# Conditioned transformer block: normalisation, attention, gated projection and MLP

A Trainium2 kernel in raw Bass, and a series of changes to it. Each change is traced through the code, then its result is given.

The kernel records one instruction list per engine in a `Lane`; each `put` that signals adds one to that lane's semaphore and returns a token, and `hold` turns tokens into waits. Stage 1 normalises chunks of 512 rows, multiplies them by split high and low weights and stores q, k and v parts in DRAM. Stage 2 walks units of (batch, head group, half): the tensor engine computes the products behind the maxima, scores, value products and denominators in PSUM banks, the scalar engine takes exponentials, the vector engine reduces and normalises, and the pool engine sums probabilities and adds gate bias rows. The output projection follows nine units behind, its last nine tiles form a tail, and stage 3 runs the MLP. Buffers are reused in small rings whose `free` or `_read` lists hold the tokens that the next writer waits for.

## The inputs

The reference program's inputs, by name, type and shape:

~~~text
x: float32 [8, 1024, 512]
cond_1024: float32 [8, 512]
L0_cond_Wqkv: float32 [512, 1536]
L0_cond_bqkv: float32 [1536]
L0_cond_Wproj: float32 [512, 512]
L0_cond_bproj: float32 [512]
L0_cond_W1: float32 [512, 2048]
L0_cond_b1: float32 [2048]
L0_cond_W2: float32 [2048, 512]
L0_cond_b2: float32 [512]
L0_cond_Wt: float32 [512, 3072]
L0_cond_bt: float32 [3072]
L0_cond_g1: float32 [512]
L0_cond_be1: float32 [512]
L0_cond_g2: float32 [512]
L0_cond_be2: float32 [512]
L1_cond_w_proj: float32 [1024, 512]
L1_cond_b_proj: float32 [1024]
L1_cond_rms_weight: float32 [512]
~~~

## The kernel

This version passes the check below. Parts that the changes do not touch are left out, as marked.

~~~python
import numpy as np
from contextlib import ExitStack
import concourse.bass as bass
from concourse import mybir
def build_block(nc, t, out):
    fp32 = mybir.dt.float32
    fp32r = mybir.dt.float32r
    ALU = mybir.AluOpType
    ACT = mybir.ActivationFunctionType
    AX = mybir.AxisListType
    class Lane:
        def __init__(self, done):
            self.done, self.count, self.todo, self.waited = done, 0, [], {}
        def put(self, make, after=(), signal=True):
            self.hold(after)
            if signal:
                self.count += 1
                self.todo.append(lambda e: make(e).then_inc(self.done, 1))
            else:
                self.todo.append(make)
            return (self.done, self.count)
        def hold(self, after):
            for sem, value in after:
                if self.waited.get(sem.name, 0) < value:
                    self.waited[sem.name] = value
                    self.todo.append(lambda e, s=sem, v=value: e.wait_ge(s, v))
        def move(self, dst, src, arrival, after=()):
            self.hold(after)
            arrival.value += 16
            dst, src = (v.bitcast(fp32) if v.dtype == fp32r else v for v in (dst, src))
            self.todo.append(lambda e: e.dma_start(dst, src).then_inc(arrival.sem, 16))
            return (arrival.sem, arrival.value)
        def run(self, engine):
            for make in self.todo:
                make(engine)
    class Arrival:
        def __init__(self, sem):
            self.sem, self.value = sem, 0
    class Ring:
        def __init__(self, buffers):
            self.buffers, self.free, self.turn = buffers, [[] for _ in buffers], 0
        def take(self):
            i = self.turn % len(self.buffers)
            self.turn += 1
            return i, self.buffers[i], self.free[i]
    B, L, D = t["x"].shape
    P = 128
    H, HD = 16, 32
    MLP = t["W1"].shape[1]
    KD = D // P
    KM = MLP // P
    CH = 512
    NCH = L // CH
    TT = CH // P
    NG = H * HD // P
    GH = P // HD
    KT = L // P
    LN_EPS, RMS_EPS, Q_EPS = 1e-5, 1e-6, 1e-5
    SCALE = float(HD) ** -0.5
    ROUND = 12582912.0
    whole = ExitStack()
    with whole:
        def sem(name):
            return whole.enter_context(nc.semaphore(name))
        ALIGN = 32
# ... lines 66 to 86 left out
            def __init__(self, top=False):
                self.ranges, self.top = [], top
            def __call__(self, name, shape, dt=fp32):
                view, span = place(name, shape, dt, self.top)
                self.ranges.append(span)
                return view
            def close(self):
                give_back(self.ranges)
                self.ranges = []
# ... lines 96 to 100 left out
        def arrival(name):
            arrivals.append(Arrival(sem(name)))
            return arrivals[-1]
        def everything():
            return ([(l.done, l.count) for l in lanes if l.count]
                    + [(a.sem, a.value) for a in arrivals if a.value])
        qk_dram = nc.dram_tensor("qk_parts", (B, 2, 2 * D, L), fp32, kind="Internal").ap()
        v_dram = nc.dram_tensor("v_rows", (B, L, D), fp32, kind="Internal").ap()
        x1_dram = nc.dram_tensor("x_after_attention", (B, L, D), fp32, kind="Internal").ap()
        rows_dram = nc.dram_tensor("cond_rows", (6, B, D), fp32, kind="Internal").ap()
        GATE1, GATE1_BIAS, GATE2, GATE2_BIAS, RMS_SCALE, RMS_SHIFT = range(6)
        psum = whole.enter_context(nc.psum_tensor("psum", [P, 8, 512], fp32))
# ... lines 113 to 122 left out
        t_ones = pool.put(lambda e: e.memset(ones[:, :], 1.0))
        def three_pass(dst, terms, after, between=None):
            parts = []
            for lh, ll, rh, rl in terms:
# ... lines 127 to 135 left out
            return token
        def split_weights(raw, hi, lo, after, subtract=None):
            t_hi = act.put(lambda e: e.activation(hi, raw, ACT.Copy), after=after)
            t_lo = (subtract or dve).put(lambda e: e.tensor_tensor(lo, raw, hi.bitcast(fp32), ALU.subtract),
                           after=list(after) + [t_hi])
            return [t_hi, t_lo]
# ... lines 142 to 160 left out
        SIDE_BANK = 2
# ... lines 162 to 165 left out
        RAW = 3 * D // 2
# ... lines 167 to 232 left out
            def col(at):
                return cols[:, at:at + KD].unsqueeze(2).to_broadcast([P, KD, B])
# ... lines 235 to 281 left out
        def next_side():
            while side_work and next(side_work[0], "end") == "end":
                side_work.pop(0)
        WR = t["w_proj"].shape[0] // P
# ... lines 286 to 405 left out
        def normalise(x_tile, xn_tile, st, mo, inv, t_in, after, eps=LN_EPS):
            for i in range(TT):
                t_s = dve.put(lambda e, i=i: e.bn_stats(st[:, i, :], x_tile[:, i, :]),
                              after=t_in + after)
            for i in range(TT):
                t_s2 = dve.put(lambda e, i=i: e.bn_aggr(mo[:, i, :], st[:, i, :]), after=[t_s])
            t_v = dve.put(lambda e: e.tensor_scalar(inv[:, :], mo[:, :, 1], eps, None, ALU.add),
                          after=[t_s2])
            t_v = dve.put(lambda e: e.reciprocal(inv[:, :], inv[:, :]), after=[t_v])
            t_q = act.put(lambda e: e.activation(inv[:, :], inv[:, :], ACT.Sqrt), after=[t_v])
            return [dve.put(lambda e, i=i: e.tensor_scalar(
                xn_tile[:, i, :], x_tile[:, i, :], mo[:, i, 0:1], inv[:, i:i + 1],
                ALU.subtract, ALU.mult), after=[t_q] + after) for i in range(TT)]
        PARTS = 3 * HD
        ROWS = PARTS + 2
        SMAX, ST, PV_BANK, DEN_BANK = (0, 1, 2), (3, 4, 5), 6, 7
# ... lines 422 to 429 left out
        XR = 4
        a_xr = [arrival(f"a_xr{i}") for i in range(XR)]
        a_x1 = [arrival(f"a_x1{i}") for i in range(2)]
        a_g = [arrival(f"a_g{i}") for i in range(2)]
        a_wp2 = arrival("a_wproj")
        N_MAX = GH * TT * NCH
        STEPS = KT // 2
        MAXIMA = (((1, 1, 1, 1), (1, 2, 1, 2)), ((1, 1, 1, 1), (1, 1, 0, 1)),
                  ((1, 1, 0, 1), (1, 1, 0, 1)), ((1, 1, 1, 1), (1, 2, 1, 1)))
        assert sum(sum(x) for step in MAXIMA for x in step) == N_MAX and len(MAXIMA) == STEPS
        LEAD = sum(sum(x) for x in MAXIMA[-1])
        def set_ones_rows(i):
            t_ones_rows.append(pool.put(lambda e: e.memset(
                k_stack[i][PARTS:ROWS, :, :].bitcast(fp32), 1.0)))
            pool.hold([t_ones_rows[i]])
        units = [(b, g, h) for b in range(B) for g in range(NG) for h in range(NCH)]
        NU = len(units)
        PER_B = NG * NCH
        k_free, q_free, vg_free = [[], []], [[], [], []], [[], []]
        t_k, t_q, t_vg, t_m, t_g = {}, {}, {}, {}, {}
        def load_keys(G):
            b, g = divmod(G, NG)
            at = D + g * P
            for n, part in enumerate((0, 1, 0)):
                t_k[G] = sp.move(
                    k_stack[G % 2][n * HD:(n + 1) * HD, :, :],
                    qk_dram[b, part, at:at + P, :].rearrange("(h d) t -> d h t", h=GH),
                    a_k[G % 2], after=k_free[G % 2])
        def load_values(G):
            b, g = divmod(G, NG)
            t_vg[G] = sp.move(
                v_group[G % 2][:, :, :],
                v_dram[b, :, g * P:(g + 1) * P].rearrange("(k p) f -> p k f", p=P),
                a_vg[G % 2], after=vg_free[G % 2])
        def load_q(u):
            b, g, h = units[u]
            for n, part in enumerate((0, 0, 1)):
                t_q[u] = sp.move(
                    q_stack[u % 3][n * HD:(n + 1) * HD, :, :],
                    qk_dram[b, part, g * P:(g + 1) * P, h * CH:(h + 1) * CH]
                    .rearrange("(h d) t -> d h t", h=GH),
                    a_q[u % 3], after=q_free[u % 3])
        gates_read = [[], []]
        def load_gates(b):
            for n, kind in enumerate((GATE1, GATE1_BIAS)):
                t_g[b] = sp.move(gates[b % 2][:, n, :], rows_dram[kind, b].partition_broadcast(P),
                                 a_g[b % 2], after=gates_read[b % 2])
        smax_banks = Ring(list(SMAX))
        st_banks = Ring(list(ST))
        def smax_tile(u, n):
            b, g, _ = units[u]
            G = b * NG + g
            h, rest = divmod(n, TT * NCH)
            i, kh = divmod(rest, NCH)
            i_b, bank, free = smax_banks.take()
            q, k = q_stack[u % 3], k_stack[G % 2]
            t_mm = pe.put(lambda e: e.matmul(
                psum[:, bank, :], q[0:PARTS, h, i * P:(i + 1) * P],
                k[0:PARTS, h, kh * CH:(kh + 1) * CH], start=True, stop=True),
                after=free + [t_k[G], t_q[u]])
            t_r = dve.put(lambda e: e.reduce_max(max_part[:, n:n + 1], psum[:, bank, :], AX.X),
                          after=[t_mm] + max_part_read)
            smax_banks.free[i_b] = [t_r]
            return t_r
        max_part_read, max_q_read, negmax_read, to_send = [], [], [], []
        def gather_max(u, t_last):
            t_c = dve.put(lambda e: e.tensor_reduce(
                max_q[:, :], max_part[:, :].rearrange("p (n k) -> p n k", k=NCH), axis=AX.X,
                op=ALU.max), after=[t_last] + max_q_read)
            max_part_read[:] = [t_c]
            to_send.append((u, t_c))
        def send_max():
            u, t_c = to_send.pop()
            i_b, bank, free = smax_banks.take()
            t_tr = pe.put(lambda e: e.transpose(psum[0:GH * TT, bank, 0:P], max_q[:, :],
                                                ident[:, :]), after=free + [t_c])
            max_q_read[:] = [t_tr]
            t_hi = dve.put(lambda e: e.tensor_scalar(
                negmax_hi[:, :], psum[0:GH * TT, bank, 0:P], -1.0, None, ALU.mult),
                after=[t_tr] + negmax_read)
            t_lo = dve.put(lambda e: e.scalar_tensor_tensor(
                negmax_lo[:, :], psum[0:GH * TT, bank, 0:P], -1.0,
                negmax_hi[:, :].bitcast(fp32), ALU.mult, ALU.subtract), after=[t_hi])
            smax_banks.free[i_b] = [t_lo]
            for n, m in enumerate((negmax_hi, negmax_lo)):
                row = q_stack[u % 3][PARTS + n:PARTS + n + 1, :, :]
                t_m[u] = sp.move(row, m[:, :], a_m[u % 3],
                                 after=[t_hi, t_lo] + q_free[u % 3])
            negmax_read[:] = [t_m[u]]
        maxima_done = []
        def next_maximum():
            u, n = divmod(len(maxima_done), N_MAX)
            if u < NU:
                maxima_done.append(smax_tile(u, n))
                if n == N_MAX - 1:
                    gather_max(u, maxima_done[-1])
        def some_maxima(count):
            for _ in range(count):
                next_maximum()
        x_read = [[], []]
        xn_read = []
        t_xn, t_h = {}, {}
        def load_x(c):
            if c < n_chunks:
                t_x[c] = sp.move(x_bufs[c % 2][:, :, :], x_chunk[c], a_x[c % 2],
                                 after=x_read[c % 2])
        def norm1(c):
            if c < n_chunks:
                t_xn[c] = normalise(x_bufs[c % 2], xn, stats, moments, inv_std, [t_x[c]], xn_read)
                x_read[c % 2] = t_xn[c]
                xn_read[:] = []
# ... lines 541 to 576 left out
        for c in range(n_chunks):
# ... lines 578 to 583 left out
            if c == n_chunks - 2:
# ... lines 585 to 588 left out
                k_stack.append(early("k_stack0", [ROWS, GH, L], fp32r))
                q_stack += [early(f"q_stack{i}", [ROWS, GH, CH], fp32r) for i in range(2)]
                v_group.append(early("v_group0", [P, KT, P]))
                max_part = early("max_part", [P, N_MAX])
                max_q = early("max_q", [P, GH * TT])
                negmax_hi = early("negmax_hi", [GH * TT, P], fp32r)
                negmax_lo = early("negmax_lo", [GH * TT, P], fp32r)
                prob_sum = early("prob_sum", [P, GH, CH])
                wproj_hi = wproj_region("wproj_hi", [P, KD, D], fp32r)
                wproj_lo = wproj_region("wproj_lo", [P, KD, D], fp32r)
# ... lines 599 to 603 left out
                t_raw = sp.move(prob_sum[:, :, :],
                                t["Wproj"].rearrange("(k p) n -> p k n", p=P), a_wp2)
            if last_chunk:
                smax_banks.free[0], smax_banks.free[1] = tr_banks.free
                smax_banks.free[2] = bank_free[SIDE_BANK]
# ... lines 609 to 611 left out
            for j in range(2 * KD):
                i_mm, bank, free = mm_banks.take()
                t_mm = three_pass(psum[:, bank, :], [
                    (wqkv_hi[:, k, j * P:(j + 1) * P], wqkv_lo[:, k, j * P:(j + 1) * P],
                     hi[:, k, :], lo[:, k, :]) for k in range(KD)],
                    after=free + t_h[c] + t_wqkv[(j + 1) * P > RAW],
                    between=next_maximum if last_chunk else None)
                i_o, o, o_free = qk_out.take()
                bias = cols[:, BQK + j:BQK + j + 1]
                t_a = act.put(lambda e, o=o, bank=bank, bias=bias: e.activation(
                    o[:, 0, :], psum[:, bank, :], ACT.Identity, bias=bias),
                    after=[t_mm, t_cols] + o_free)
                t_b = dve.put(lambda e, o=o, bank=bank, bias=bias: e.scalar_tensor_tensor(
                    o[:, 1, :], psum[:, bank, :], bias, o[:, 0, :].bitcast(fp32),
                    ALU.add, ALU.subtract), after=[t_a] + o_free)
                mm_banks.free[i_mm] = [t_b]
                t_st = sp.move(qk_dram[b, :, j * P:(j + 1) * P, half * CH:(half + 1) * CH]
                               .rearrange("s p t -> p s t"), o[:, :, :], a_qk[i_o],
                               after=[t_a, t_b])
# ... lines 631 to 635 left out
                if j not in (1, 2):
                    next_side()
            if last_chunk:
                send_max()
            for i in range(TT):
                i_mm, bank, free = mm_banks.take()
                t_mm = three_pass(psum[:, bank, :], [
                    (hi[:, k, i * P:(i + 1) * P], lo[:, k, i * P:(i + 1) * P],
                     wqkv_hi[:, k, 2 * D:3 * D], wqkv_lo[:, k, 2 * D:3 * D]) for k in range(KD)],
                    after=free,
                    between=next_maximum if last_chunk and len(maxima_done) < N_MAX + LEAD
                    else None)
                i_o, o, o_free = v_out.take()
                t_v = dve.put(lambda e, o=o, bank=bank: e.tensor_tensor(
                    o[:, :], psum[:, bank, :], bv[:, :], ALU.add), after=[t_mm, t_bv] + o_free)
                mm_banks.free[i_mm] = [t_v]
                at = half * CH + i * P
                t_st = sp.move(v_dram[b, at:at + P, :], o[:, :], a_v[i_o], after=[t_v])
                v_out.free[i_o] = [t_st]
            hT.free[i_h] = [t_mm]
        s1_done = everything()
        s1.close()
        for lane in (act, dve, pool, sp):
            lane.hold(s1_done)
        for i in range(len(ST)):
            st_banks.free[i] = mm_banks.free[i]
        s2 = sb = Region()
        k_stack.append(sb("k_stack1", [ROWS, GH, L], fp32r))
        set_ones_rows(1)
        q_stack.append(sb("q_stack2", [ROWS, GH, CH], fp32r))
        v_group.append(sb("v_group1", [P, KT, P]))
        probs = [sb(f"probs{i}", [P, GH, 2, CH]) for i in range(3)]
        project_region = Region(top=True)
        sb = project_region
        attn = [None, None]
        attn[(B - 1) % 2] = sb("attn_last", [P, NG, L])
        attn[B % 2] = s2("attn_other", [P, NG, L])
        attn_hi = [sb(f"attn_hi{i}", [P, NG, P], fp32r) for i in range(2)]
        attn_lo = [sb(f"attn_lo{i}", [P, NG, P], fp32r) for i in range(2)]
        x_res = [sb(f"x_res{i}", [P, D]) for i in range(XR)]
        x1_out = [sb(f"x1_out{i}", [P, D]) for i in range(2)]
        gates = [None, None]
        gates[(B - 1) % 2] = sb("gates_last", [P, 2, D])
        gates[B % 2] = s2("gates_other", [P, 2, D])
        den_inv = sb("den_inv", [P, CH])
        weighted = [sb(f"weighted{i}", [P, CH]) for i in range(2)]
        probs_read = [[], [], []]
        attn_hi_read = [[], []]
        attn_read = [[], []]
        attn_done = {}
        pv_free, den_free = list(mm_banks.free[3]), list(mm_banks.free[4])
        x1_read = [[], []]
        xr_read = [[] for _ in range(XR)]
        t_xr = {}
        def load_x_res(n):
            b, i = divmod(n, KT)
            t_xr[n] = sp.move(x_res[n % XR][:, :], t["x"][b, i * P:(i + 1) * P, :], a_xr[n % XR],
                              after=xr_read[n % XR])
        t_xg = {}
        def add_gated_bias(n):
            b = n // KT
            t_xg[n] = pool.put(lambda e: e.tensor_tensor(
                x_res[n % XR][:, :], x_res[n % XR][:, :], gates[b % 2][:, 1, :], ALU.add),
                after=[t_xr[n], t_g[b]])
        def project(n, ready=None, ring=None):
            b, i = divmod(n, KT)
            src = attn[b % 2]
            cut = slice(i * P, (i + 1) * P)
            hi, lo = attn_hi[n % 2], attn_lo[n % 2]
            read = attn_hi_read[n % 2]
            t_hi = act.put(lambda e: e.activation(hi[:, :, :], src[:, :, cut], ACT.Copy),
                           after=(ready or attn_done[b]) + read)
            t_lo = dve.put(lambda e: e.tensor_tensor(
                lo[:, :, :], src[:, :, cut], hi[:, :, :].bitcast(fp32), ALU.subtract),
                after=[t_hi] + read)
            if i == KT - 1:
                attn_read[b % 2] = [t_hi, t_lo]
            used = []
            def multiply():
                i_b, bank, free = ring.take() if ring else (None, DEN_BANK, den_free)
                t_mm = products(bank, free + [t_hi, t_lo] + t_wproj)
                attn_hi_read[n % 2] = [t_mm]
                used.extend((i_b, bank, t_mm))
            def products(bank, after):
                for k in range(KD):
                    for a, w in ((hi, wproj_hi), (hi, wproj_lo), (lo, wproj_hi)):
                        last = k == KD - 1 and a is lo
                        t_mm = pe.put(lambda e, k=k, a=a, w=w, last=last: e.matmul(
                            psum[:, bank, :], a[:, k, :], w[:, k, :],
                            start=(k == 0 and a is hi and w is wproj_hi), stop=last),
                            after=after, signal=last)
                return t_mm
            def residual():
                i_b, bank, t_mm = used
                o = x1_out[n % 2]
                t_y = dve.put(lambda e: e.tensor_tensor(
                    o[:, :], psum[:, bank, :], gates[b % 2][:, 0, :], ALU.mult),
                    after=[t_mm, t_g[b]] + x1_read[n % 2])
                if ring:
                    ring.free[i_b] = [t_y]
                else:
                    den_free[:] = [t_y]
                t_x1 = dve.put(lambda e: e.tensor_tensor(
                    o[:, :], o[:, :], x_res[n % XR][:, :], ALU.add), after=[t_y, t_xg[n]])
                xr_read[n % XR] = [t_x1]
                if i == KT - 1:
                    gates_read[b % 2] = [t_x1]
                x1_read[n % 2] = [sp.move(x1_dram[b, i * P:(i + 1) * P, :], o[:, :], a_x1[n % 2],
                                          after=[t_x1])]
            return multiply, residual
        def slot(u, s):
            return (u * (KT // 2) + s) % len(probs)
        def value_products(u, s, j):
            b, g, _ = units[u]
            G = b * NG + g
            kt = 2 * s + j
            pb = probs[slot(u, s)]
            for h in range(GH):
                t_pv = pe.put(lambda e, h=h: e.matmul(
                    psum[h * HD:(h + 1) * HD, PV_BANK, :],
                    v_group[G % 2][:, kt, h * HD:(h + 1) * HD], pb[:, h, j, :],
                    start=(kt == 0), stop=(kt == KT - 1)),
                    after=(t_p[u, s] + [t_vg[G]] + pv_free) if h == 0 else (),
                    signal=(h == GH - 1))
            return t_pv
        load_gates(0)
        SUMMED = STEPS - 1
        LAST = KT // 2 - 1
        PROJ_LAG = PER_B + 1
        t_weighted, t_den = {}, {}
        weighted_read = [[], []]
        def sum_probs(u, s, t_p):
            pb = probs[slot(u, s)]
            if s == 0:
                t_sum = pool.put(lambda e: e.tensor_tensor(
                    prob_sum[:, :, :], pb[:, :, 0, :], pb[:, :, 1, :], ALU.add),
                    after=t_p + prob_sum_read)
            else:
                for j in range(2):
                    t_sum = pool.put(lambda e, j=j: e.tensor_tensor(
                        prob_sum[:, :, :], prob_sum[:, :, :], pb[:, :, j, :], ALU.add),
                        after=t_p + t_summed)
                    t_summed[:] = [t_sum]
            t_summed[:] = [t_sum]
        t_summed = []
        def denominators(u, n, last):
            term = prob_sum[:, :, :] if last else probs[slot(u, LAST)][:, :, n, :]
            for h in range(GH):
                t = pe.put(lambda e, h=h: e.matmul(
                    psum[h * HD:(h + 1) * HD, DEN_BANK, :], ones[:, :], term[:, h, :],
                    start=(n == 0), stop=last),
                    after=(t_summed if last else ()) or [t_ones] + den_free,
                    signal=(h == GH - 1))
            t_den[u] = t
            if last:
                prob_sum_read[:] = [t]
            else:
                probs_read[slot(u, LAST)] = probs_read[slot(u, LAST)] + [t]
        def normalise_attention(u):
            b, g, half = units[u]
            pieces = 4
            for n in range(pieces):
                cut = slice(n * CH // pieces, (n + 1) * CH // pieces)
                t_i = dve.put(lambda e, cut=cut: e.reciprocal(
                    den_inv[:, cut], psum[:, DEN_BANK, cut]), after=[t_den[u]] + den_inv_read)
                if n == pieces - 1:
                    den_free[:] = [t_i]
                yield
            t_n = dve.put(lambda e: e.tensor_tensor(
                attn[b % 2][:, g, half * CH:(half + 1) * CH], weighted[u % 2][:, :],
                den_inv[:, :], ALU.mult), after=[t_i, t_weighted[u]] + attn_read[b % 2])
            den_inv_read[:] = [t_n]
            weighted_read[u % 2] = [t_n]
            attn_done[b] = [t_n]
            yield
        den_inv_read = []
        def last_values(u):
            for j in range(2):
                t_pv = value_products(u, LAST, j)
            probs_read[slot(u, LAST)] = [t_pv]
            b, g, half = units[u]
            if half == NCH - 1:
                vg_free[(b * NG + g) % 2] = [t_pv]
            t_weighted[u] = act.put(lambda e: e.activation(
                weighted[u % 2][:, :], psum[:, PV_BANK, :], ACT.Copy),
                after=[t_pv] + weighted_read[u % 2])
            pv_free[:] = [t_weighted[u]]
        residuals = []
        t_p = {}
        for u, (b, g, half) in enumerate(units):
            G = b * NG + g
            if half == 0 and (G + 1) * NCH < NU:
                load_keys(G + 1)
            if u + 2 < NU:
                load_q(u + 2)
            if u % PER_B == 2 and b >= 1:
                load_gates(b)
            tile = u - PROJ_LAG
            if tile >= 0:
                load_x_res(tile)
            normal, halves = [], []
            for s in range(STEPS):
                pb = probs[slot(u, s)]
                t_p[u, s] = []
                def scores(h, s=s, pb=pb):
                    q, k = q_stack[u % 3], k_stack[G % 2]
                    for j in range(2):
                        kt = 2 * s + j
                        i_b, bank, free = st_banks.take()
                        t_mm = pe.put(lambda e, bank=bank, kt=kt: e.matmul(
                            psum[:, bank, :], k[0:ROWS, h, kt * P:(kt + 1) * P],
                            q[0:ROWS, h, :], start=True, stop=True),
                            after=free + [t_m[u], t_q[u], t_k[G], t_ones_rows[G % 2]])
                        t_e = act.put(lambda e, bank=bank, j=j: e.activation(
                            pb[:, h, j, :], psum[:, bank, :], ACT.Exp, scale=SCALE),
                            after=[t_mm] + probs_read[slot(u, s)])
                        st_banks.free[i_b] = [t_e]
                    t_p[u, s].append(t_e)
                    if s == LAST and h == GH - 1:
                        q_free[u % 3] = [t_mm]
                        if half == NCH - 1:
                            k_free[G % 2] = [t_mm]
                def values(j, s=s):
                    t_pv = value_products(u, s - 1, j)
                    if j == 1:
                        probs_read[slot(u, s - 1)] = [t_pv] + t_summed
                def step_work(half_step):
                    at = (s, half_step)
                    if at == (0, 0) and u > 0:
                        last_values(u - 1)
                        if residuals:
                            residuals.pop()()
                    if at == (0, 0) and half == 0 and (G + 1) * NCH < NU:
                        load_values(G + 1)
                    if at == (0, 1) and u > 0:
                        denominators(u - 1, 0, False)
                        denominators(u - 1, 1, False)
                    if at == (1, 0) and u > 0:
                        denominators(u - 1, 2, True)
                        normal.append(normalise_attention(u - 1))
                        next(normal[0], None)
                    if at == (1, 0):
                        if tile >= 0:
                            add_gated_bias(tile)
                            halves.extend(project(tile))
                        sum_probs(u, 0, t_p[u, 0])
                    if s > 0 and s < 3:
                        values(half_step)
                    if at == (3, 0):
                        values(0)
                        values(1)
                    if s > 0 and at != (1, 0) and normal:
                        next(normal[0], None)
                    if at == (3, 1):
                        normal.clear()
                        if tile >= 0:
                            halves.pop(0)()
                            residuals.append(halves.pop())
                for half_step in range(2):
                    for part in (0, 1):
                        some_maxima(MAXIMA[s][half_step][2 * part])
                        if part == 0:
                            scores(2 * half_step)
                        else:
                            if to_send:
                                send_max()
                            scores(2 * half_step + 1)
                        some_maxima(MAXIMA[s][half_step][2 * part + 1])
                        if part == 0:
                            step_work(half_step)
                if 0 < s < SUMMED:
                    sum_probs(u, s, t_p[u, s])
        tail = list(range(NU - PROJ_LAG, B * KT))
        assert tail[0] >= TT, "stage 3 starts with a chunk that the tail would write"
        before_last = attn_done[B - 1]
        for tile in tail[:XR - 1]:
            load_x_res(tile)
        add_gated_bias(tail[0])
        multiply, residual = project(tail[0], ring=smax_banks)
        last_values(NU - 1)
        residuals.pop()()
        load_x_res(tail[XR - 1])
        denominators(NU - 1, 0, False)
        denominators(NU - 1, 1, False)
        multiply()
        residual()
        load_x_res(tail[XR])
        denominators(NU - 1, 2, True)
        s2_done = everything()
        add_gated_bias(tail[1])
        halves = project(tail[1], before_last, smax_banks)
        for _ in normalise_attention(NU - 1):
            pass
        for region in (s2, early):
            region.close()
        for lane in (act, dve, pool, sp):
            lane.hold(s2_done)
        s3 = sb = Region()
        HB = 2
        NPC = KM // HB
# ... lines 936 to 939 left out
        t_w1, t_w2 = [], []
        def piece_buffers(count):
            for _ in range(count):
                n = len(w1_hi)
                for part, name in ((w1_hi, "w1_hi"), (w1_lo, "w1_lo")):
                    part.append(s3(f"{name}{n}", [P, KD, HB * P], fp32r))
                for part, name in ((w2_hi, "w2_hi"), (w2_lo, "w2_lo")):
                    part.append(s3(f"{name}{n}", [P, HB, D], fp32r))
        def load_weights(m):
            n, which = divmod(m, 2)
# ... lines 950 to 960 left out
            def split():
                t_s = split_weights(view, hi[n][:, :, :], lo[n][:, :, :], [t_r], pool)
                w_raw.free[i_r] = t_s
                done.append(t_s)
# ... lines 965 to 967 left out
        def next_weights():
            while len(loaded) < len(w_raw.buffers):
                m = next(pieces, None)
                if m is None:
                    break
                loaded.append(load_weights(m))
            loaded.pop(0)()
# ... lines 975 to 990 left out
        ACC = (0, 1, 2, 3)
# ... lines 992 to 999 left out
        def load_x1(c):
            b, half = divmod(c, NCH)
            t_x1[c] = sp.move(x1[c % 2][:, :, :],
                              x1_dram[b, half * CH:(half + 1) * CH, :]
                              .rearrange("(t p) d -> p t d", p=P), a_x1r[c % 2],
                              after=x1_free[c % 2] + x1_written)
        def load_rows3(b):
            for n in range(4):
                t_rows3[b] = sp.move(rows3[:, n, :],
                                     rows_dram[GATE2 + n, b].partition_broadcast(P), a_r3,
                                     after=rows3_free)
        def add_bias(c):
            b = c // NCH
            return pool.put(lambda e: e.tensor_tensor(
                x1[c % 2][:, :, :], x1[c % 2][:, :, :],
                rows3[:, 1, :].unsqueeze(1).to_broadcast([P, TT, D]), ALU.add),
                after=[t_rows3[b]] + t_norm[c])
        t_norm, t_biased = {}, {}
        lag = []
        def up(c, i):
# ... lines 1020 to 1039 left out
            work.free[i_w] = [t_lo]
            def down():
                for n in range(TT):
                    cut = slice(n * P, (n + 1) * P)
                    pairs = ((0, w2_hi[piece]), (0, w2_lo[piece]), (1, w2_hi[piece]))
                    for m, (part, w2) in enumerate(pairs):
                        last = i == KM - 1 and m == 2
                        t_d = pe.put(lambda e, n=n, cut=cut, part=part, w2=w2, m=m, last=last:
                                     e.matmul(psum[:, ACC[n], :], gp[:, part, cut],
                                              w2[:, at, :], start=(i == 0 and m == 0),
                                              stop=last),
                                     after=([t_hi, t_lo] + t_w2[piece]
                                            + (acc_free[n] if i == 0 else [])) if m == 0 else (),
                                     signal=m == 2)
                    t_down[n] = t_d
                g_parts.free[i_g] = [t_d]
            return down
        t_down = [None] * TT
        def finish_first(c):
            b = c // NCH
            t_x2 = []
            for n in range(TT):
                i_w, w, w_free = work.take()
                t_y = dve.put(lambda e, n=n, w=w: e.tensor_tensor(
                    w[:, :], psum[:, ACC[n], :], rows3[:, 0, :], ALU.mult),
                    after=[t_down[n], t_rows3[b]] + w_free)
                acc_free[n] = [t_y]
                t_x2.append(dve.put(lambda e, n=n, w=w: e.tensor_tensor(
                    x1[c % 2][:, n, :], x1[c % 2][:, n, :], w[:, :], ALU.add),
                    after=[t_y, t_biased[c]]))
                work.free[i_w] = [t_x2[-1]]
            return t_x2
        def finish_second(c, t_x2):
            for n in range(TT):
                i_w, w, w_free = work.take()
                t_s = act.put(lambda e, n=n, w=w: e.activation(
                    w[:, :], x1[c % 2][:, n, :], ACT.Square,
                    accum_out=square_sum[:, n:n + 1]), after=[t_x2[n]] + w_free + square_read)
                work.free[i_w] = [t_s]
            t_r = dve.put(lambda e: e.tensor_scalar(
                square_sum[:, :], square_sum[:, :], 1.0 / D, RMS_EPS, ALU.mult, ALU.add),
                after=[t_s])
            t_r = dve.put(lambda e: e.reciprocal(square_sum[:, :], square_sum[:, :]),
                          after=[t_r])
            return act.put(lambda e: e.activation(square_sum[:, :], square_sum[:, :], ACT.Sqrt),
                           after=[t_r])
        def finish_third(c, t_r, n):
            b, half = divmod(c, NCH)
            i_y, y, y_free = y_out.take()
            t_a = dve.put(lambda e: e.scalar_tensor_tensor(
                y[:, :], x1[c % 2][:, n, :], square_sum[:, n:n + 1], rows3[:, 2, :],
                ALU.mult, ALU.mult), after=[t_r, t_rows3[b]] + y_free)
            t_b = pool.put(lambda e: e.tensor_tensor(y[:, :], y[:, :], rows3[:, 3, :], ALU.add),
                           after=[t_a])
            at = half * CH + n * P
            t_st = sp.move(out[b, at:at + P, :], y[:, :], a_y[i_y], after=[t_b])
            y_out.free[i_y] = [t_st]
            if n == TT - 1:
                square_read[:] = [t_a]
                x1_free[c % 2] = [t_a]
                rows3_free[:] = [t_b]
        def norm2(c):
            t_norm[c] = normalise(x1[c % 2], xn_mlp, stats, moments, inv_std, [t_x1[c]], xn_read)
        def transpose_h(c, blocks=range(KD)):
            b = c // NCH
            if blocks[0] == 0:
                t_h[c] = []
                xn_read[:] = []
            for f in blocks:
                i_tr, bank, free = tr_banks.take()
                for i in range(TT):
                    t_tr = pe.put(lambda e, i=i, f=f, bank=bank: e.transpose(
                        psum[:, bank, i * P:(i + 1) * P], xn_mlp[:, i, f * P:(f + 1) * P],
                        ident[:, :]), after=t_norm[c] + free, signal=(i == TT - 1))
                xn_read.append(t_tr)
                i_w, w, w_free = work.take()
                t_f = dve.put(lambda e, f=f, bank=bank, w=w: e.tensor_scalar(
                    w[:, :], psum[:, bank, :], ln_scale[:, 1, f, b:b + 1],
                    ln_shift[:, 1, f, b:b + 1], ALU.mult, ALU.add),
                    after=[t_tr] + t_ln2 + w_free)
                tr_banks.free[i_tr] = [t_f]
                t_hi = act.put(lambda e, f=f, w=w: e.activation(
                    h_hi[:, f, :], w[:, :], ACT.Copy), after=[t_f] + h_free)
                t_lo = dve.put(lambda e, f=f, w=w: e.tensor_tensor(
                    h_lo[:, f, :], w[:, :], h_hi[:, f, :].bitcast(fp32), ALU.subtract),
                    after=[t_hi] + h_free)
                work.free[i_w] = [t_lo]
                t_h[c] += [t_hi, t_lo]
        load_x1(0)
        loaded.append(load_weights(next(pieces)))
        tr_banks.free[:] = st_banks.free[1:3]
        up_banks.free[:] = [list(pv_free), list(den_free)]
        for n, tile in enumerate(tail[1:], 1):
            now = halves
            if n + 1 < len(tail):
                after_it = tail[n + 1]
                add_gated_bias(after_it)
                halves = project(after_it, before_last if after_it % KT < KT // 2 else None,
                                 smax_banks)
            for part in now:
                part()
            if n + XR < len(tail):
                load_x_res(tail[n + XR])
            if n == 3:
                norm2(0)
            if n in (5, 6):
                transpose_h(0, range(2 * n - 10, 2 * n - 8))
            if len(t_w2) < NPC // 2:
                next_weights()
        for m in range(TT - 1):
            acc_free[m] = smax_banks.free[m]
        acc_free[TT - 1] = st_banks.free[0]
        tail_done = everything()
        load_rows3(0)
        x1_written += tail_done
        for region in (wproj_region, project_region):
            region.close()
        while len(t_w2) < NPC // 2:
            next_weights()
        piece_buffers(NPC - NPC // 2)
        for c in range(n_chunks + 1):
            b, half = divmod(c, NCH)
            live = c < n_chunks
            if live and c > 0:
                transpose_h(c)
            for down in lag:
                down()
            lag = []
            if c >= 1:
                t_x2 = finish_first(c - 1)
            if live:
                for i in range(KM):
                    if c == 0 and i >= 2 and len(t_w2) < NPC:
                        if i == 2:
                            for lane in (act, dve, pool):
                                lane.hold(tail_done)
                        next_weights()
                        if len(t_w2) == NPC:
                            raw_free = [x for free in w_raw.free for x in free]
                            w_raw_region.close()
# ... lines 1180 to 1182 left out
                            y_out.free[:] = [raw_free, raw_free]
                    lag.append(up(c, i))
                    if len(lag) > 2:
                        lag.pop(0)()
                    if c >= 1 and i == 2:
                        t_r = finish_second(c - 1, t_x2)
                    if c >= 1 and 3 <= i < 3 + TT:
                        finish_third(c - 1, t_r, i - 3)
                    if i == 10 and c + 1 < n_chunks:
                        load_x1(c + 1)
                    if i == 9 and c > 0 and half == 0:
                        load_rows3(b)
                    if i == 10:
# ... lines 1196 to 1208 left out
        def _(engine):
            sp.run(engine)
        @block.scalar
        def _(engine):
            act.run(engine)
        @block.vector
        def _(engine):
            dve.run(engine)
        @block.gpsimd
        def _(engine):
            pool.run(engine)
        @block.tensor
        def _(engine):
            pe.run(engine)
_SHORT = {"cond_1024": "cond"}
def kernel(**inputs):
# ... lines 1225 to 1228 left out
    for name, a in inputs.items():
# ... lines 1230 to 1232 left out
        tensors[short] = nc.dram_tensor(f"in_{short}", a.shape, mybir.dt.from_np(a.dtype),
                                        kind="ExternalInput").ap()
    x = arrays["in_x"]
    out = nc.dram_tensor("out_0", x.shape, mybir.dt.from_np(x.dtype), kind="ExternalOutput").ap()
# ... lines 1237 to 1240 left out
~~~

## The check

Each version is built for the chip and then run in the instruction-level simulator with its race detector on. The run must end, and the outputs must be finite and agree with the reference within bounds. A version can fail by a data race (a PSUM bank conflict among them), a semaphore race, a deadlock, NaN or inf, wrong values, a read of memory that it has not written, or a refusal by the build. The simulator fills memory that was never written with NaN and refuses most reads of bytes that still belong to an earlier tile.

## Change 1, to the kernel above

~~~diff
--- before.py
+++ after.py
@@ -523,6 +523,9 @@
                 maxima_done.append(smax_tile(u, n))
                 if n == N_MAX - 1:
                     gather_max(u, maxima_done[-1])
+        def early_maximum():
+            if len(maxima_done) < N_MAX + LEAD:
+                next_maximum()
         def some_maxima(count):
             for _ in range(count):
                 next_maximum()
@@ -615,7 +618,7 @@
                     (wqkv_hi[:, k, j * P:(j + 1) * P], wqkv_lo[:, k, j * P:(j + 1) * P],
                      hi[:, k, :], lo[:, k, :]) for k in range(KD)],
                     after=free + t_h[c] + t_wqkv[(j + 1) * P > RAW],
-                    between=next_maximum if last_chunk else None)
+                    between=early_maximum if last_chunk else None)
                 i_o, o, o_free = qk_out.take()
                 bias = cols[:, BQK + j:BQK + j + 1]
                 t_a = act.put(lambda e, o=o, bank=bank, bias=bias: e.activation(
@@ -643,8 +646,7 @@
                     (hi[:, k, i * P:(i + 1) * P], lo[:, k, i * P:(i + 1) * P],
                      wqkv_hi[:, k, 2 * D:3 * D], wqkv_lo[:, k, 2 * D:3 * D]) for k in range(KD)],
                     after=free,
-                    between=next_maximum if last_chunk and len(maxima_done) < N_MAX + LEAD
-                    else None)
+                    between=early_maximum if last_chunk else None)
                 i_o, o, o_free = v_out.take()
                 t_v = dve.put(lambda e, o=o, bank=bank: e.tensor_tensor(
                     o[:, :], psum[:, bank, :], bv[:, :], ALU.add), after=[t_mm, t_bv] + o_free)
~~~

The change passes a new `early_maximum`, which stops at `N_MAX + LEAD`, to `three_pass` in both loops of the last chunk. Two things are to be checked: whether all `N_MAX` maxima of unit 0 are issued, and `to_send` filled, before the first `send_max`, and whether the capped head start lets the `MAXIMA` schedule set every later `t_m[u]` before `scores` uses it.

`N_MAX` is 32 and `MAXIMA[-1]` sums to 9, so `early_maximum` stops at 41. `gather_max` fills `to_send` with the 32nd maximum, and `send_max` pops that list. In the kernel above the first loop must already issue those 32, because popping an empty list would stop the build. A cap of 41 refuses none of them, and below 64 only unit 0 can stand in `to_send`.

Call the head start S. Each trip adds 32 maxima. `scores` of unit u+1 indexes `t_m[u + 1]` as trip u+1 opens, and the last `if to_send` of trip u follows 31 of its maxima, so S + 31 must reach 64. The kernel above meets S of 33; the second loop now offers `between` on every trip and takes every call below 41, so S lies from 33 to 41. At 41 the needed maximum is the 23rd, 10 + 7 + 6, at the end of step 2. A trip reaches unit u+2 at most, whose `load_q(u + 2)` and keys are issued before its steps begin.

Verdict: it passes the check.

Result: the version passed the check.

## Change 2, to the kernel above

~~~diff
--- before.py
+++ after.py
@@ -434,10 +434,7 @@
         a_wp2 = arrival("a_wproj")
         N_MAX = GH * TT * NCH
         STEPS = KT // 2
-        MAXIMA = (((1, 1, 1, 1), (1, 2, 1, 2)), ((1, 1, 1, 1), (1, 1, 0, 1)),
-                  ((1, 1, 0, 1), (1, 1, 0, 1)), ((1, 1, 1, 1), (1, 2, 1, 1)))
-        assert sum(sum(x) for step in MAXIMA for x in step) == N_MAX and len(MAXIMA) == STEPS
-        LEAD = sum(sum(x) for x in MAXIMA[-1])
+        LEAD = N_MAX // STEPS
         def set_ones_rows(i):
             t_ones_rows.append(pool.put(lambda e: e.memset(
                 k_stack[i][PARTS:ROWS, :, :].bitcast(fp32), 1.0)))
@@ -691,12 +688,6 @@
             b, i = divmod(n, KT)
             t_xr[n] = sp.move(x_res[n % XR][:, :], t["x"][b, i * P:(i + 1) * P, :], a_xr[n % XR],
                               after=xr_read[n % XR])
-        t_xg = {}
-        def add_gated_bias(n):
-            b = n // KT
-            t_xg[n] = pool.put(lambda e: e.tensor_tensor(
-                x_res[n % XR][:, :], x_res[n % XR][:, :], gates[b % 2][:, 1, :], ALU.add),
-                after=[t_xr[n], t_g[b]])
         def project(n, ready=None, ring=None):
             b, i = divmod(n, KT)
             src = attn[b % 2]
@@ -710,6 +701,9 @@
                 after=[t_hi] + read)
             if i == KT - 1:
                 attn_read[b % 2] = [t_hi, t_lo]
+            t_xg = pool.put(lambda e: e.tensor_tensor(
+                x_res[n % XR][:, :], x_res[n % XR][:, :], gates[b % 2][:, 1, :], ALU.add),
+                after=[t_xr[n], t_g[b]])
             used = []
             def multiply():
                 i_b, bank, free = ring.take() if ring else (None, DEN_BANK, den_free)
@@ -736,7 +730,7 @@
                 else:
                     den_free[:] = [t_y]
                 t_x1 = dve.put(lambda e: e.tensor_tensor(
-                    o[:, :], o[:, :], x_res[n % XR][:, :], ALU.add), after=[t_y, t_xg[n]])
+                    o[:, :], o[:, :], x_res[n % XR][:, :], ALU.add), after=[t_y, t_xg])
                 xr_read[n % XR] = [t_x1]
                 if i == KT - 1:
                     gates_read[b % 2] = [t_x1]
@@ -873,19 +867,17 @@
                     if at == (1, 0) and u > 0:
                         denominators(u - 1, 2, True)
                         normal.append(normalise_attention(u - 1))
-                        next(normal[0], None)
                     if at == (1, 0):
-                        if tile >= 0:
-                            add_gated_bias(tile)
-                            halves.extend(project(tile))
                         sum_probs(u, 0, t_p[u, 0])
                     if s > 0 and s < 3:
                         values(half_step)
                     if at == (3, 0):
                         values(0)
                         values(1)
+                        if tile >= 0:
+                            halves.extend(project(tile))
                     if s > 0 and at != (1, 0) and normal:
-                        next(normal[0], None)
+                        next(normal[0])
                     if at == (3, 1):
                         normal.clear()
                         if tile >= 0:
@@ -893,14 +885,14 @@
                             residuals.append(halves.pop())
                 for half_step in range(2):
                     for part in (0, 1):
-                        some_maxima(MAXIMA[s][half_step][2 * part])
+                        next_maximum()
                         if part == 0:
                             scores(2 * half_step)
                         else:
                             if to_send:
                                 send_max()
                             scores(2 * half_step + 1)
-                        some_maxima(MAXIMA[s][half_step][2 * part + 1])
+                        next_maximum()
                         if part == 0:
                             step_work(half_step)
                 if 0 < s < SUMMED:
@@ -910,7 +902,6 @@
         before_last = attn_done[B - 1]
         for tile in tail[:XR - 1]:
             load_x_res(tile)
-        add_gated_bias(tail[0])
         multiply, residual = project(tail[0], ring=smax_banks)
         last_values(NU - 1)
         residuals.pop()()
@@ -922,7 +913,6 @@
         load_x_res(tail[XR])
         denominators(NU - 1, 2, True)
         s2_done = everything()
-        add_gated_bias(tail[1])
         halves = project(tail[1], before_last, smax_banks)
         for _ in normalise_attention(NU - 1):
             pass
@@ -1133,7 +1123,6 @@
             now = halves
             if n + 1 < len(tail):
                 after_it = tail[n + 1]
-                add_gated_bias(after_it)
                 halves = project(after_it, before_last if after_it % KT < KT // 2 else None,
                                  smax_banks)
             for part in now:
~~~

The change issues maxima at an even rate, moves the gated bias add into `project`, calls `project` at step `(3, 0)`, and advances `normalise_attention` with a bare `next`. Two things are to be checked: whether `normalise_attention` yields at least once for every `next(normal[0])`, and whether each `x_res` tile is loaded before its bias add and biased exactly once before `residual` reads it.

`normalise_attention` yields four times in the `pieces` loop and once after `t_n`, five in all. The condition `s > 0 and at != (1, 0) and normal` holds at `(1, 1)`, `(2, 0)`, `(2, 1)`, `(3, 0)` and `(3, 1)`, which makes five calls of `next`, so no call meets an exhausted generator. The fourth sets `den_free` and the fifth issues `t_n`, both ahead of `halves.pop(0)()` at `(3, 1)`. The unit loop makes 4 × 2 × 2 × 2 = 32 `next_maximum()` calls, equal to `N_MAX`. The last `if to_send` of a trip follows 31 of them, as before, so the head start from stage 1 must still be at least 33; the gate, now 40 instead of 41, refuses no call below that.

`load_x_res(tile)` stands before the steps of its trip and `project(tile)` at `(3, 0)`, where the pool add waits for `t_xr[n]`. Every `add_gated_bias` call is gone and `project` runs once per tile, so each tile is biased once; `residual` waits for that `t_xg`. In the tail, entries 0 to 2 are loaded before the first `project`, entry 3 after `residuals.pop()()`, entry 4 after `residual()`, and entry n+4 after the parts of entry n. `project` of entry n+1 thus finds its load issued, and each slot's previous reader is already in `xr_read`.

Verdict: it passes the check.

Result: the version passed the check.

## Change 3, to the kernel above

~~~diff
--- before.py
+++ after.py
@@ -710,6 +710,9 @@
                 after=[t_hi] + read)
             if i == KT - 1:
                 attn_read[b % 2] = [t_hi, t_lo]
+            t_xg = pool.put(lambda e: e.tensor_tensor(
+                x_res[n % XR][:, :], x_res[n % XR][:, :], gates[b % 2][:, 1, :], ALU.add),
+                after=[t_xr[n], t_g[b]])
             used = []
             def multiply():
                 i_b, bank, free = ring.take() if ring else (None, DEN_BANK, den_free)
@@ -736,7 +739,7 @@
                 else:
                     den_free[:] = [t_y]
                 t_x1 = dve.put(lambda e: e.tensor_tensor(
-                    o[:, :], o[:, :], x_res[n % XR][:, :], ALU.add), after=[t_y, t_xg[n]])
+                    o[:, :], o[:, :], x_res[n % XR][:, :], ALU.add), after=[t_y, t_xg])
                 xr_read[n % XR] = [t_x1]
                 if i == KT - 1:
                     gates_read[b % 2] = [t_x1]
~~~

The change puts a pool addition of the gate bias row to `x_res` inside `project` and makes `residual` wait for that token. Two things are to be checked: whether `gates[b % 2][:, 1, :]` is added to each `x_res` tile exactly once across `add_gated_bias` and `project`, and whether all pool writes to that tile are ordered among themselves and before `t_x1`.

In the unit loop at `(1, 0)`, `add_gated_bias(tile)` puts a pool add of `gates[b % 2][:, 1, :]` into `x_res[n % XR]`, and the next line calls `project(tile)`, which now puts the same add again. Tile 0 in trip 9 is the first. Every tile therefore carries the bias row twice, which alone makes the output wrong wherever that row is not zero.

The second add reads the `x_res` bytes that the first one writes. Its `after` is `[t_xr[n], t_g[b]]`, both already waited for by the pool lane, so `hold` emits no wait at all. The first add's token lies in the outer `t_xg[n]`, and nothing names it any more. `sum_probs`, by contrast, passes `t_summed` to each of its updates. The Trainium skill's GPSIMD page says that completion gates only what waits on the instruction's semaphore and does not hold back the next Pool instruction.

`t_x1` waits for the second add, but no semaphore wait orders the two adds: the second reads `x_res[0]` unsynchronised. This comes before any output is compared, so the race is met ahead of the doubled bias.

Verdict: it fails with a data race.

Result: the version failed with a data race.

~~~text
RaceCondition: Single-core race (core 0)
READ(x_res0_123) without proper synchronization with prior op WRITE(x_res0_123) which is Pool instruction #57, but this READ is only synchronized with Pool instructions through #55.
Prior Instruction I-17710 :  PL TensorTensor wait:S[a_g0]>=32 out=[dt.float32@x_res0_123_set:[[512, 128], [1, 512]]] in=[dt.float32@x_res0_123_set:[[512, 128], [1, 512]], dt.float32@gates_other_130_set+512:[[1024, 128], [1, 512]]] op=AluOpType.add  update:S[pool_done]++1
Current Instruction I-17711 :  PL TensorTensor out=[dt.float32@x_res0_123_set:[[512, 128], [1, 512]]] in=[dt.float32@x_res0_123_set:[[512, 128], [1, 512]], dt.float32@gates_other_130_set+512:[[1024, 128], [1, 512]]] op=AluOpType.add  update:S[pool_done]++1
~~~

## Change 4, on top of change 2

This one passes the check and is taken as given; later changes start from it.

~~~diff
--- before.py
+++ after.py
@@ -520,9 +520,6 @@
                 maxima_done.append(smax_tile(u, n))
                 if n == N_MAX - 1:
                     gather_max(u, maxima_done[-1])
-        def some_maxima(count):
-            for _ in range(count):
-                next_maximum()
         x_read = [[], []]
         xn_read = []
         t_xn, t_h = {}, {}
~~~

## Change 5, on top of change 4

~~~diff
--- before.py
+++ after.py
@@ -819,7 +819,7 @@
                 load_keys(G + 1)
             if u + 2 < NU:
                 load_q(u + 2)
-            if u % PER_B == 2 and b >= 1:
+            if u % PER_B == 1 and b >= 1:
                 load_gates(b)
             tile = u - PROJ_LAG
             if tile >= 0:
@@ -897,12 +897,11 @@
         tail = list(range(NU - PROJ_LAG, B * KT))
         assert tail[0] >= TT, "stage 3 starts with a chunk that the tail would write"
         before_last = attn_done[B - 1]
-        for tile in tail[:XR - 1]:
+        for tile in tail[:XR]:
             load_x_res(tile)
         multiply, residual = project(tail[0], ring=smax_banks)
         last_values(NU - 1)
         residuals.pop()()
-        load_x_res(tail[XR - 1])
         denominators(NU - 1, 0, False)
         denominators(NU - 1, 1, False)
         multiply()
~~~

The change calls `load_gates` one unit earlier in each batch and loads `x_res` for `tail[XR - 1]` together with the first tail tiles. Two things are to be checked: whether `gates_read[b % 2]` already holds the last reader of the `gates` buffer when `load_gates` uses it, and whether `xr_read` already holds the last reader of the slot that `tail[XR - 1]` overwrites.

`gates_read[b % 2]` gets a token only in the `residual` of a tile with `i == KT - 1`. The last tile using the buffer before batch b is 8(b-2)+7 = 8b-9. With `PROJ_LAG` 9 it is projected in trip 8b, and its `residual` waits in `residuals` until `(0, 0)` of trip 8b+1. `u % PER_B == 1` puts `load_gates(b)` at the top of that same trip, before any `step_work`.

Take b = 2, trip 17, buffer `gates[0]`. `gates_read[0]` is still empty, so two moves go out unheld and take `a_g[0]` from 32 towards 64. Only then is tile 7's `t_y` put; it reads `gates[0][:, 0, :]` and waits for `t_g[0]`, a count of 32 reached long before. The read is unordered with the new write and can meet batch 2's gate row.

The tail holds a second fault. `tail[XR - 1]` is tile NU-6, sharing its slot with tile NU-10, whose `residual` is still pending, so `xr_read` holds the older reader of tile NU-14. That move comes after the whole unit loop, so the gates are met first.

Verdict: it fails with a data race.

Result: the version failed with a data race.

~~~text
RaceCondition: Single-core race (core 0)
READ(gates_other_130) without proper synchronization with prior op WRITE(gates_other_130) that updates a_g0 to 48, but this READ only waited on a_g0 >= 32. The prior op is SDMA packets on HWDGE queue of SP (qSPDynamicHW) engines 0,1,2,3,4,5,6,7,8,9,10,11,12,13,14,15 (#396 on engine 0).
Prior Instruction I-1038 :  SP DMACopy out=[dt.float32@gates_other_130_set:[[1024, 128], [1, 512]]] in=[dt.float32@cond_rows_set+1024:[[0, 128], [1, 512]]] queue=qSPDynamicHW mode=Copy oob_is_err=True cce_op=AluOpType.bypass single_packet=False ant_dge_precooked=True  update:S[a_g0]+=16
[cut]
~~~

## Change 6, on top of change 4

~~~diff
--- before.py
+++ after.py
@@ -434,7 +434,10 @@
         a_wp2 = arrival("a_wproj")
         N_MAX = GH * TT * NCH
         STEPS = KT // 2
-        LEAD = N_MAX // STEPS
+        MAXIMA = (((1, 1, 1, 1), (1, 2, 1, 2)), ((1, 1, 1, 1), (1, 1, 0, 1)),
+                  ((1, 1, 0, 1), (1, 1, 0, 1)), ((1, 1, 1, 1), (1, 2, 1, 1)))
+        assert sum(sum(x) for step in MAXIMA for x in step) == N_MAX and len(MAXIMA) == STEPS
+        LEAD = sum(sum(x) for x in MAXIMA[-1])
         def set_ones_rows(i):
             t_ones_rows.append(pool.put(lambda e: e.memset(
                 k_stack[i][PARTS:ROWS, :, :].bitcast(fp32), 1.0)))
~~~

The change brings back the `MAXIMA` table and its assertion and computes `LEAD` from the table's last step, while the unit loop keeps its direct `next_maximum()` calls. Two things are to be checked: whether `t_q` and `t_k` exist for every unit that `smax_tile` reaches with this lead, and whether every unit's `gather_max` and `send_max` still come before the `scores` that need `t_m[u]`.

`MAXIMA` sums to 10 + 7 + 6 + 9 = 32 over four steps, so the assertion holds and `LEAD` is 9 instead of 8. Its only printed use is the gate `len(maxima_done) < N_MAX + LEAD`, now 41, the same gate and value as in the kernel above, so the head start S is the one of that kernel. There `q_stack` holds two buffers until `q_stack2` is placed, so S cannot pass 64. Trip u then reaches maximum 64 + 32u + 31 at most, counted from 0, which belongs to unit u+2. `load_q(u + 2)` and `load_keys(G + 1)` stand ahead of the steps that need them.

The unit loop makes 32 direct calls a trip. `scores` of unit u+1 indexes `t_m[u + 1]` as trip u+1 opens, and the last `if to_send` of trip u follows 31 calls, so S must be at least 33. The version it starts from needs the same 33, and a higher gate lets through every call that it does. With S at 44, `gather_max` comes with the 20th call, and the next `send_max` check, after the 23rd, is still in step 2.

Verdict: it passes the check.

Result: the version passed the check.

## Change 7, on top of change 4

~~~diff
--- before.py
+++ after.py
@@ -897,7 +897,7 @@
         tail = list(range(NU - PROJ_LAG, B * KT))
         assert tail[0] >= TT, "stage 3 starts with a chunk that the tail would write"
         before_last = attn_done[B - 1]
-        for tile in tail[:XR - 1]:
+        for tile in tail[:XR]:
             load_x_res(tile)
         multiply, residual = project(tail[0], ring=smax_banks)
         last_values(NU - 1)
~~~

The change extends the first tail load loop to `tail[:XR]` and keeps the later `load_x_res(tail[XR - 1])`. Two things are to be checked: whether the `x_res` slot of `tail[XR - 1]` is overwritten only after the pending `residual` of the tile that last used it has read it, and whether the two loads of that slot are ordered with each other and its readers.

`NU` is `B * PER_B`, a multiple of 8, so `tail[XR - 1]`, tile NU-6, uses `x_res[2]`, as does tile NU-10. Tile NU-10 is loaded at the top of trip NU-1 and projected in it, and its `residual` is left in `residuals` when the unit loop ends. `xr_read[2]` therefore still holds `t_x1` of tile NU-14. The widened loop issues tile NU-6's move before `residuals.pop()()`, held only by that older token, which vouches for the arrival of tile NU-14 and not of tile NU-10.

Two moves thus write `x_res[2]` with no wait for the first one's arrival between them. The Trainium skill's DMA page says that placing two DMAs on one queue does not order their writes and that a semaphore wait must. The pool add and the pending `residual` of tile NU-10 can also find the new rows there.

The kept `load_x_res(tail[XR - 1])` is a second fault: it waits for tile NU-10's `t_x1` but not for the first load of its own rows. It is issued after `residuals.pop()()`, so the loop's move is met first.

Verdict: it fails with a data race.

Result: the version failed with a data race.

~~~text
RaceCondition: Single-core race (core 0)
WRITE(x_res2_125) without proper synchronization with prior op WRITE(x_res2_125) that updates a_xr2 to 224, but this WRITE only waited on a_xr2 >= 208. Both are SDMA packets (numbered per (queue, engine) ring, over the whole run, in the order their producers registered them): prior is packets on HWDGE queue of SP (qSPDynamicHW) engines 0,1,2,3,4,5,6,7,8,9,10,11,12,13,14,15 (#812 on engine 0); current is packets on HWDGE queue of SP (qSPDynamicHW) engines 0,1,2,3,4,5,6,7,8,9,10,11,12,13,14,15 (#817 on engine 0): same ring (engine 0), but no packet from #812 up to (not including) #817 carries DM [cut]
[cut]
~~~
